# A change to a kernel

A Trainium2 kernel in raw Bass. Each change is traced through the code before it is run; then its result is given, and at the end why.

## The inputs

From the reference program:

~~~python
kernel_name = 'mk_gnn_preln_d2_gnn_r8_c2b661'
~~~

The reference program's inputs, by name, type and shape:

~~~text
x: float32 [6250, 256]
src: int32 [106250]
dst: int32 [106250]
edge_type_16: int32 [106250]
L0_gnn_W_w: float32 [256, 256]
L0_gnn_W_b: float32 [256]
L0_gnn_a: float32 [256]
L1_gnn_W_r: float32 [16, 256, 256]
L1_gnn_W0_w: float32 [256, 256]
L1_gnn_W0_b: float32 [256]
~~~

## The kernel

This version passes the check below. Parts that the changes do not touch are left out, as marked.

~~~python
from contextlib import ExitStack
import numpy as np
import concourse.bass as bass
from concourse import mybir
F32 = mybir.dt.float32
BF16 = mybir.dt.bfloat16
I32 = mybir.dt.int32
ALU = mybir.AluOpType
ACT = mybir.ActivationFunctionType
AX = mybir.AxisListType
P = 128
NODES, DIM, HEADS, HD, RELS, EDGES = 6250, 256, 2, 128, 16, 106250
TILES = -(-NODES // P)
# ... lines 14 to 17 left out
CCOL = 50
CHUNKS = ECOL // CCOL
SORTS = 2
ALLC = SORTS * CHUNKS
GRAN = 8
GCOLS = -(-(EPART * CCOL + TILES * (GRAN - 1)) // (P * GRAN))
HI = GCOLS * GRAN
SUB = 4
GROUP = SUB * P
GPG = GROUP // GRAN
UNROLL = 4
MAXGRAN = (EDGES + CHUNKS * TILES * (GRAN - 1)) // GRAN
GROUPS = (MAXGRAN + TILES * (GPG - 1)) // GPG
GROUPS = -(-GROUPS // UNROLL) * UNROLL
REGION = GROUPS * GPG + CHUNKS * GCOLS * P
PADLOC = 1000.0
BIG = float(2.0 ** 100)
SLOPE = 0.2
EPS = 1e-5
TW = 260
HW = HD + 1
TCOL = 2 * HW
class Step:
    def __init__(self, v, least, rnd):
        self.v, self.least, self.round = v, least, rnd
    def slot(self, ring):
        return self.least % ring
    def past(self, n):
        return self.least >= n
def repeat(eng, n, unroll, stages):
    lags = [lag for lag, _ in stages]
    first = -(-(max(lags) + unroll) // unroll) * unroll
    rounds = max(0, (n - first) // unroll)
    def static(j):
        for lag, fn in stages:
            if 0 <= j - lag < n:
                fn(Step(j - lag, j - lag, (j - lag) // unroll))
    for j in range(first):
        static(j)
    if rounds:
        with eng.Fori(0, rounds) as it:
            for u in range(unroll):
                for lag, fn in stages:
                    base = first + u - lag
                    fn(Step(it * unroll + base, base, it + base // unroll))
    for j in range(first + rounds * unroll, n + max(lags)):
        static(j)
def build(nc, A, out):
    ctx = ExitStack()
    with ctx:
        def sb(name, shape, dt=F32):
            return ctx.enter_context(nc.sbuf_tensor(name, shape, dt))
        def sem(name):
            return ctx.enter_context(nc.semaphore(name))
        wh_table = nc.dram_tensor("wh_table", [TILES * P, TW], F32, kind="Internal").ap()
        rel_table = nc.dram_tensor("rel_table", [TILES * P * RELS, DIM], F32, kind="Internal").ap()
        records = nc.dram_tensor("records", [SORTS * REGION, GRAN], F32, kind="Internal").ap()
        gtile_dram = nc.dram_tensor("gtile_dram", [SORTS, 3 * P], I32, kind="Internal").ap()
        X = sb("X", [P, TILES, DIM])
# ... lines 77 to 82 stand in the diff
        rstd = sb("rstd", [P, TILES])
        nbias = sb("nbias", [P, TILES])
        eps = sb("eps", [P, 1])
# ... lines 86 to 92 stand in the diff
        class Carve:
            def __init__(self, at=0):
                self.at = at
            def __call__(self, shape, dt=F32):
                n = int(np.prod(shape))
                w = n if dt in (F32, I32) else -(-n // 2)
                v = arena[:, self.at:self.at + w]
# ... lines 100 to 108 left out
        def psum(stack, name, shape, dt=F32):
            return stack.enter_context(nc.psum_tensor(name, shape, dt))
        carve = Carve()
        tile_hot = [carve([TILES, CCOL], BF16) for _ in range(2)]
        rank = [carve([TILES, CCOL]) for _ in range(2)]
        lo_hot = [carve([CCOL, P]) for _ in range(1)]
        hi_val = [carve([CCOL, HI]) for _ in range(1)]
        scan_keep = carve([TILES, CCOL], BF16)
        edge_tile = carve([SORTS, ECOL])
# ... lines 118 to 123 stand in the diff
        hbuf = [sb(f"hbuf{i}", [P, DIM]) for i in range(2)]
        hT = [sb(f"hT{i}", [P, 2, P]) for i in range(2)]
        proj = [sb(f"proj{i}", [P, TW + 2]) for i in range(2)]
        stats = sb("stats", [P, TILES, 6])
        Wx = sbe("Wx", [P, 2, TW + 2])
        abc = sbe("abc", [P, 2 * HD])
        w_in = sbe("w_in", [P, 2, DIM])
# ... lines 131 to 134 left out
        iota_i = sbe("iota_i", [P, P], I32)
        totals = [sbe(f"totals{i}", [P, TILES], BF16) for i in range(2)]
        gran_i = [sbe(f"gran_i{i}", [P, 2, TILES], I32) for i in range(2)]
        gran_f = [sbe(f"gran_f{i}", [P, 2, TILES]) for i in range(2)]
        pos_f = [sbe(f"pos_f{i}", [P, CCOL]) for i in range(2)]
        pos_i = [sbe(f"pos_i{i}", [P, 4, CCOL], I32) for i in range(2)]
        gran_n = sbe("gran_n", [P, TILES, ALLC])
# ... lines 142 to 148 stand in the diff
            pB = [psum(ps, f"pB{i}", [P, 512]) for i in range(2)]
            pC = [psum(ps, f"pC{i}", [P, 512]) for i in range(2)]
            edges_in, weights_in, x_in, zeroed = sem("edges_in"), sem("weights_in"), sem("x_in"), sem("zeroed")
            pool_c, consts, dve_c = sem("pool_c"), sem("consts"), sem("dve_c")
            x_padded, stats_done, std_done, ln_ready = (sem("x_padded"), sem("stats_done"), sem("std_done"), sem("ln_ready"))
            w_ready = sem("w_ready")
            h_ready, hT_ps, hT_ready, proj_ps, proj_ready = (sem("h_ready"), sem("hT_ps"), sem("hT_ready"),
                                                             sem("proj_ps"), sem("proj_ready"))
            proj_out = [sem(f"proj_out{i}") for i in range(2)]
            st_a = sem("st_a")
            sort_a, sort_c, sort_d = sem("sort_a"), sem("sort_c"), sem("sort_d")
            counted, ranked_in, hots, compact, packed_ready = (sem("counted"), sem("totals_ready"), sem("hots"),
                                                               sem("compact"), sem("packed_ready"))
            with nc.Block() as block:
                @block.sync
                def _(sp):
                    for n, name in enumerate(("src", "dst", "edge_type_16")):
                        sp.dma_start(edge_i[0:EPART, n, :], A[name].rearrange("(p c) -> p c", c=ECOL)).then_inc(edges_in, 16)
                    sp.wait_ge(x_padded, 1)
                    sp.dma_start(X[:, 0:FULL, :], A["x"][0:FULL * P, :].rearrange("(t p) d -> p t d", p=P)).then_inc(x_in, 16)
                    sp.dma_start(X[0:REST, FULL, :], A["x"][FULL * P:NODES, :]).then_inc(x_in, 16)
                    sp.dma_start(w_in[:, :, :], A["L0_gnn_W_w"].rearrange("(k p) n -> p k n", p=P)).then_inc(weights_in, 16)
                    sp.dma_start(abc[:, :], A["L0_gnn_a"].rearrange("(o n) -> o n", o=1).to_broadcast([P, 2 * HD])).then_inc(weights_in, 16)
                    sp.dma_start(b_in[:, :], A["L0_gnn_W_b"].rearrange("(o n) -> o n", o=1)).then_inc(weights_in, 16)
                    sp.wait_ge(x_padded, 2)
                    for s in range(SORTS):
                        rows = records[s * REGION:s * REGION + GROUPS * GPG, :].rearrange("(g r) w -> g (r w)", r=GPG)
                        for g in range(0, GROUPS, P):
                            m = min(P, GROUPS - g)
                            sp.dma_start(rows[g:g + m, :], zero[0:m, :]).then_inc(zeroed, 16)
                    def store(k):
                        sp.wait_ge(proj_ready, k.v + 1)
                        sp.dma_start(wh_table.rearrange("(t p) c -> t p c", p=P)[bass.ds(k.v, 1), :, :].rearrange("t p c -> p (t c)"),
                                     proj[k.slot(2)][:, 0:TW]).then_inc(proj_out[k.slot(2)], 16)
# ... lines 183 to 185 left out
                    sp.wait_ge(zeroed, 16 * SORTS * -(-GROUPS // P))
                @block.gpsimd
                def _(g):
                    g.iota(iota_i[:, :], pattern=[[1, P]], base=0, channel_multiplier=0).then_inc(pool_c, 1)
                    g.memset(ident[:, :], 0.0).then_inc(pool_c, 1)
# ... lines 191 to 197 left out
                def _(act):
                    act.wait_ge(stats_done, TILES)
                    act.activation(rstd[:, :], mv[:, :, 1], ACT.Sqrt, bias=eps[:, 0:1]).then_inc(std_done, 1)
                    act.wait_ge(ln_ready, 1)
                    def norm(k):
                        if k.past(2):
                            act.wait_ge(hT_ps, k.v - 1)
                        act.activation(hbuf[k.slot(2)][:, :], X[:, bass.ds(k.v, 1), :].rearrange("p t d -> p (t d)"), ACT.Relu,
                                       bias=nbias[:, bass.ds(k.v, 1)], scale=rstd[:, bass.ds(k.v, 1)]).then_inc(h_ready, 1)
# ... lines 207 to 211 left out
                    def move_proj(k):
                        act.wait_ge(proj_ps, k.v + 1)
                        if k.past(2):
                            act.wait_ge(proj_out[k.slot(2)], k.round * 16)
                        act.activation(proj[k.slot(2)][:, 0:TW], pP[k.slot(2)][:, 0:TW], ACT.Copy)
                        act.activation(SM[:, bass.ds(k.v, 1), 0:2].rearrange("p t c -> p (t c)"), pP[k.slot(2)][:, TW:TW + 2], ACT.Copy).then_inc(proj_ready, 1)
# ... lines 218 to 223 left out
                def layernorm_stats(v):
                    def one(k):
                        v.bn_stats(stats[:, bass.ds(k.v, 1), :].rearrange("p t c -> p (t c)"),
                                   X[:, bass.ds(k.v, 1), :].rearrange("p t d -> p (t d)")).then_inc(st_a, 1)
# ... lines 228 to 234 left out
                    v.scalar_tensor_tensor(nbias[:, :], mv[:, :, 0], -1.0, rstd[:, :], ALU.mult, ALU.mult).then_inc(ln_ready, 1)
                @block.vector
                def _(v):
                    n = [0]
                    def chain(ins):
                        n[0] += 1
# ... lines 241 to 247 stand in the diff
                    v.memset(one_row[:, :], 1.0)
                    v.memset(SM[:, :, 2:4], -BIG)
                    v.memset(scan_keep[:, :, :], 1.0)
                    v.memset(edge_tile[:, :, :], -1.0)
                    v.memset(edge_val[:, :, :], 0.0)
                    v.memset(Wx[:, :, :], 0.0)
                    chain(v.memset(row1[:, :], 0.0))
                    v.memset(scan_keep[:, :, 0:1], 0.0)
                    v.memset(row1[:, HD:HD + 1], 1.0)
                    v.memset(row1[:, HW + HD:HW + HD + 1], 1.0)
# ... lines 258 to 263 stand in the diff
                    chain(v.tensor_single_scalar(ints[E, 1, :], edge_i[E, 0, :], 127, ALU.bitwise_and))
                    v.tensor_copy(edge_tile[E, 0, :], ints[E, 0, :])
                    chain(v.scalar_tensor_tensor(edge_val[E, 0, :], edge_i[E, 1, :], float(P), ints[E, 1, :], ALU.mult, ALU.add))
                    chain(v.tensor_scalar(edge_val[E, 0, :], edge_val[E, 0, :], 1.0, None, ALU.add))
                    v.scalar_tensor_tensor(edge_val[E, 1, :], edge_i[E, 0, :], float(RELS), edge_i[E, 2, :], ALU.mult, ALU.add)
                    v.tensor_single_scalar(ints[E, 0, :], edge_i[E, 1, :], 7, ALU.arith_shift_right)
# ... lines 270 to 274 left out
                    for k in range(3):
                        w_rows, w_to = (w_in[:, k, :], Wx[:, k, :]) if k < 2 else (b_in[0:1, :], row1[0:1, :])
                        q = slice(0, P if k < 2 else 1)
                        for h in range(HEADS):
                            v.tensor_copy(w_to[:, h * HW:h * HW + HD], w_rows[:, h * HD:(h + 1) * HD])
                            for c, a in ((TCOL + h, HD), (TW + h, 0)):
                                chain(v.tensor_tensor_reduce(out=prod[q, :], in0=w_rows[:, h * HD:(h + 1) * HD], in1=abc[q, a:a + HD],
                                                             scale=1.0, scalar=0.0, op0=ALU.mult, op1=ALU.add,
# ... lines 283 to 286 left out
                    def count(k):
# ... lines 288 to 292 left out
                        v.tensor_tensor(tile_hot[sl], keys[:, None, :].to_broadcast([P, TILES, CCOL]),
                                        iota[:, 0:TILES, None].to_broadcast([P, TILES, CCOL]), ALU.is_equal).then_inc(sort_a, 1)
                        v.wait_ge(sort_a, 2 * k.v + 1)
                        v.tensor_tensor_scan(rank[sl].rearrange("p b t -> p (b t)"), scan_keep.rearrange("p b t -> p (b t)"),
                                             tile_hot[sl].rearrange("p b t -> p (b t)"), 0.0, ALU.mult, ALU.add).then_inc(sort_a, 1)
                        v.wait_ge(sort_a, 2 * k.v + 2)
                        v.tensor_copy(totals[sl][:, :], rank[sl][:, :, CCOL - 1]).then_inc(ranked_in, 1)
                    def place(k):
# ... lines 301 to 332 left out
                        v.tensor_tensor(hi_val[0], iota[:, None, 0:HI].to_broadcast([P, CCOL, HI]),
                                        pi[:, 3, :, None].to_broadcast([P, CCOL, HI]), ALU.is_equal).then_inc(sort_d, 1)
# ... lines 335 to 340 left out
                def _(pe):
                    pe.wait_ge(w_ready, 1)
                    def transpose_h(k):
# ... lines 344 to 346 left out
                        for j in range(2):
                            last = pe.transpose(pT[k.slot(2)][:, j, :], hbuf[k.slot(2)][:, j * P:(j + 1) * P], ident[:, :])
# ... lines 349 to 364 left out
                    def compaction(k):
# ... lines 366 to 368 left out
                        for t in range(CCOL):
                            last = pe.matmul(pC[k.slot(2)][:, 0:HI], lo_hot[0][:, t, :], hi_val[0][:, t, :], start=(t == 0), stop=(t == CCOL - 1))
                        last.then_inc(compact, 1)
                    repeat(pe, ALLC, 2, [(0, count), (1, compaction)])
        carve = Carve()
        after = carve([TILES, ALLC])
# ... lines 375 to 391 left out
        with ExitStack() as ps:
# ... lines 393 to 398 left out
            with nc.Block() as block:
                @block.gpsimd
                def _(g):
                    g.iota(gid_i, pattern=[[P, GCOLS]], base=0, channel_multiplier=1).then_inc(p2p, 1)
                    g.iota(group_i, pattern=[[P, 3]], base=0, channel_multiplier=1).then_inc(p2p, 1)
                    for s in range(SORTS):
                        g.iota(unused_i[:, s * CHUNKS:(s + 1) * CHUNKS], pattern=[[GCOLS * P, CHUNKS]],
                               base=s * REGION + GROUPS * GPG, channel_multiplier=0).then_inc(p2p, 1)
# ... lines 407 to 417 left out
                def _(act):
                    act.wait_ge(dest_ready, 1)
                    def stage(k):
                        sl = k.slot(2)
                        if k.past(2):
                            act.wait_ge(scattered[sl], k.round * (16 * GCOLS))
# ... lines 424 to 427 left out
                def _(sp):
# ... lines 429 to 432 left out
                    sp.wait_ge(gt_out, 16 * SORTS)
                    sp.dma_start(gtile[0:1, :, :], gtile_dram[:, 0:GROUPS].rearrange("(o s) g -> o s g", o=1)).then_inc(gt_in, 16)
                    sp.wait_ge(gt_in, 16)
                @block.vector
                def _(v):
# ... lines 438 to 472 left out
                    for s in range(SORTS):
                        cs = slice(s * CHUNKS, (s + 1) * CHUNKS)
                        full = [P, CHUNKS, GCOLS, TILES + 1]
                        chain(v.tensor_tensor(ge, gid[:, None, :, None].to_broadcast(full), gran_at[:, cs, None, :].to_broadcast(full), ALU.is_ge))
                        chain(v.tensor_tensor(ge, ge, delta[:, cs, None, :].to_broadcast(full), ALU.mult))
                        chain(v.tensor_reduce(dest[:, cs, :], ge, AX.X, ALU.add))
                    v.tensor_tensor(dest_i, dest, gid[:, None, :].to_broadcast([P, ALLC, GCOLS]), ALU.add).then_inc(dest_ready, 1)
# ... lines 480 to 485 stand in the diff
        QG = -(-GROUPS // P)
        rec_in = carve([SORTS, QG, GROUP])
        pk = carve([SORTS, GROUPS, SUB])
        nul = carve([GROUPS * SUB])
        qi = carve([GROUPS * SUB], I32)
        loc_i = carve([GROUPS * SUB], I32)
        rel_i = carve([GROUPS * SUB], I32)
# ... lines 493 to 495 left out
        with ExitStack() as ps:
            pR = [psum(ps, f"pR{i}", [P, SUB, P]) for i in range(2)]
            pD = [psum(ps, f"pD{i}", [P, 512]) for i in range(2)]
            rec_ld, rec_ps, rec_mv, p3, deg_hot, deg_ps, deg_add = (sem("rec_ld"), sem("rec_ps"), sem("rec_mv"), sem("p3"), sem("deg_hot"),
                                                                    sem("deg_ps"), sem("deg_add"))
            blocks = [(s, q) for s in range(SORTS) for q in range(QG)]
            with nc.Block() as block:
# ... lines 503 to 509 left out
                def _(pe):
                    pe.wait_ge(rec_ld, 16 * len(blocks))
                    for n, (s, q) in enumerate(blocks):
# ... lines 513 to 516 left out
                        for j in range(SUB):
                            last = pe.transpose(pR[n % 2][:, j, 0:m], view[:, j, :], ident[0:m, 0:m])
                        last.then_inc(rec_ps, 1)
                    def count(k):
# ... lines 521 to 523 left out
                        for c in range(SUB):
                            last = pe.matmul(pD[k.slot(2)][:, 0:RELS], node_hot[k.slot(2)][:, c, :], rel_hot[k.slot(2)][:, c, :],
                                             start=(c == 0), stop=(c == SUB - 1))
                        last.then_inc(deg_ps, 1)
                    repeat(pe, GROUPS, UNROLL, [(0, count)])
                @block.vector
                def _(v):
# ... lines 531 to 541 left out
                    for s in range(SORTS):
                        val = pk[:, s, :, :].rearrange("p g j -> p (g j)")
                        loc = slot_loc[s][:, :, :].rearrange("p g j -> p (g j)")
                        row = slot_idx[s][:, :, :].rearrange("p g j -> p (g j)")
                        v.tensor_scalar(nul, val, 0.0, PADLOC, ALU.is_equal, ALU.mult)
                        chain(v.tensor_scalar(qi, val, -1.0, 0.0, ALU.add, ALU.max))
# ... lines 548 to 553 stand in the diff
                        sl = k.slot(2)
                        if k.past(2):
                            v.wait_ge(deg_ps, k.v - 1)
                        for c in range(SUB):
                            v.tensor_scalar(node_hot[sl][:, c, :], iota[:, :], slot_loc[1][:, bass.ds(k.v, 1), c], None, ALU.is_equal)
                        v.tensor_tensor(rel_hot[sl], iota[:, None, 0:RELS].to_broadcast([P, SUB, RELS]),
                                        slot_rel[:, bass.ds(k.v, 1), :].rearrange("p g j -> p (g j)")[:, :, None].to_broadcast([P, SUB, RELS]), ALU.is_equal).then_inc(deg_hot, 1)
# ... lines 561 to 563 left out
                        if k.past(1):
                            v.wait_ge(deg_add, k.v)
                        d = deg[:, bass.ds(b, 1), :].rearrange("p t r -> p (t r)")
                        v.tensor_tensor(d, d, pD[k.slot(2)][:, 0:RELS], ALU.add).then_inc(deg_add, 1)
                    repeat(v, GROUPS, UNROLL, [(0, hot), (1, add)])
# ... lines 569 to 756 stand in the diff
            pH = [psum(ps, f"qH{i}", [P, 512]) for i in range(UNROLL)]
            w_ld, own_ready, d_c, x_c, x2_done, st2, st2_done, std2, ln2 = (sem(x) for x in (
                "w_ld", "own_ready", "d_c", "x_c", "x2_done", "st2", "st2_done", "std2", "ln2"))
            own_in = [sem(f"own_in{i}") for i in range(2)]
            own_used = sem("own_used")
            h2_ready, h2T_ps, h2T_ready, root_ps, root_add, rel_ps, w0_ps, w0_ready = (sem(x) for x in (
                "h2_ready", "h2T_ps", "h2T_ready", "root_ps", "root_add", "rel_ps", "w0_ps", "w0_ready"))
            rel_act, rel_dve = sem("rel_act"), sem("rel_dve")
            rel_st = [sem(f"rel_st{i}") for i in range(2)]
            with nc.Block() as block:
                @block.sync
                def _(sp):
# ... lines 769 to 771 left out
                    sp.dma_start(w0[:, :, :], A["L1_gnn_W0_w"].rearrange("(k p) n -> p k n", p=P)).then_inc(w_ld, 16)
# ... lines 773 to 788 left out
                def _(v):
                    den = acc[:, :, :].rearrange("p t (h w) -> p t h w", w=HW)[:, :, :, HD]
                    v.tensor_scalar(alone[:, :, :], den, 0.0, None, ALU.is_equal)
                    v.tensor_scalar(rden[:, :, :], den, 1e-30, None, ALU.max).then_inc(d_c, 1)
                    v.wait_ge(d_c, 1)
                    v.reciprocal(rden[:, :, :], rden[:, :, :]).then_inc(d_c, 1)
                    v.wait_ge(d_c, 2)
                    def residual(k):
                        t = bass.ds(k.v, 1)
                        for h in range(HEADS):
                            x = X[:, t, h * HD:(h + 1) * HD].rearrange("p t d -> p (t d)")
                            last = v.scalar_tensor_tensor(x, acc[:, t, h * HW:h * HW + HD].rearrange("p t d -> p (t d)"),
                                                          rden[:, t, h], x, ALU.mult, ALU.add)
                        last.then_inc(x_c, 1)
                        v.wait_ge(x_c, k.v + 1)
                        v.wait_ge(own_in[k.slot(2)], (k.round + 1) * 16)
                        for h in range(HEADS):
                            x = X[:, t, h * HD:(h + 1) * HD].rearrange("p t d -> p (t d)")
                            last = v.scalar_tensor_tensor(x, own[k.slot(2)][:, h * HW:h * HW + HD], alone[:, t, h], x, ALU.mult, ALU.add)
                        last.then_inc(own_used, 1)
                    def stat(k):
                        v.bn_stats(stats[:, bass.ds(k.v, 1), :].rearrange("p t c -> p (t c)"),
                                   X[:, bass.ds(k.v, 1), :].rearrange("p t d -> p (t d)")).then_inc(st2, 1)
# ... lines 812 to 820 left out
                    v.scalar_tensor_tensor(nbias[:, :], mv[:, :, 0], -1.0, rstd[:, :], ALU.mult, ALU.mult).then_inc(ln2, 1)
                    v.wait_ge(w0_ps, 1)
                    v.tensor_copy(W0T[:, :, :].rearrange("p k n -> p (k n)"), pO[0][:, :]).then_inc(w0_ready, 1)
# ... lines 824 to 841 left out
                def _(act):
# ... lines 843 to 845 left out
                    def norm(k):
                        if k.past(2):
                            act.wait_ge(h2T_ps, k.v - 1)
                        act.activation(hbuf[k.slot(2)][:, :], X[:, bass.ds(k.v, 1), :].rearrange("p t d -> p (t d)"), ACT.Relu,
                                       bias=nbias[:, bass.ds(k.v, 1)], scale=rstd[:, bass.ds(k.v, 1)]).then_inc(h2_ready, 1)
# ... lines 851 to 858 left out
                def _(pe):
                    pe.wait_ge(w_ld, 64)
                    for k in range(2):
                        for m in range(2):
                            last = pe.transpose(pO[0][:, k * DIM + m * P:k * DIM + (m + 1) * P], w0[:, m, k * P:(k + 1) * P], ident[:, :])
                    last.then_inc(w0_ps, 1)
                    pe.wait_ge(w0_ready, 1)
                    def transpose_h(k):
# ... lines 867 to 869 left out
                        for j in range(2):
                            last = pe.transpose(pT[0][:, j, :], hbuf[k.slot(2)][:, j * P:(j + 1) * P], ident[:, :])
                        last.then_inc(h2T_ps, 1)
                    def products(k):
# ... lines 874 to 880 left out
                        for j in range(8):
# ... lines 882 to 884 left out
                            for i in range(2):
                                last = pe.matmul(pH[j % 4][:, :], h[:, i, :], wr[:, i, j * 512:(j + 1) * 512], start=(i == 0), stop=(i == 1))
                            last.then_inc(rel_ps, 1)
                    repeat(pe, TILES, 2, [(0, transpose_h), (1, products)])
        carve = Carve()
# ... lines 890 to 896 left out
        with ExitStack() as ps:
# ... lines 898 to 904 left out
            with nc.Block() as block:
                @block.gpsimd
                def _(g):
                    def gather(k):
# ... lines 909 to 918 left out
                def _(act):
                    def index(k):
# ... lines 921 to 931 left out
                def _(pe):
                    def spread(k):
                        sl = k.slot(2)
                        pe.wait_ge(hot1, k.v + 1)
                        if k.past(2):
                            pe.wait_ge(ot1, k.v - 1)
                        for c in range(SUB):
                            last = pe.transpose(qX[sl][:, c, :], hot[sl][:, c, :], identb[:, :])
                        last.then_inc(hotT, 1)
                    def expand(k):
                        sl = k.slot(2)
                        b = pe.value_load(gtile[0:1, 1, bass.ds(k.v, 1)], min_val=0, max_val=TILES - 1)
                        pe.wait_ge(ot1, k.v + 1)
                        if k.past(2):
                            pe.wait_ge(w1_done, k.v - 1)
                        for c in range(SUB):
                            last = pe.matmul(qE[sl][:, c * RELS:(c + 1) * RELS], OT1[sl][:, c, :],
                                             inv_deg[:, bass.ds(b, 1), :].rearrange("p t r -> p (t r)"), start=True, stop=True)
                        last.then_inc(deg_ex, 1)
                    def aggregate(k):
# ... lines 952 to 956 left out
                        for c in range(SUB):
                            last = pe.matmul(qA[sl][:, 0:DIM], W1[sl][:, c, :], G1[k.slot(UNROLL)][:, c, :], start=(c == 0), stop=(c == SUB - 1))
# ... lines 959 to 961 left out
                def _(v):
# ... lines 963 to 971 left out
                    def weigh(k):
                        sl = k.slot(2)
                        v.wait_ge(deg_ex, k.v + 1)
                        v.wait_ge(hot1, k.v + 1)
                        if k.past(2):
                            v.wait_ge(w1_done, k.v - 1)
                        v.tensor_tensor(rprod[sl], rhot[sl], qE[sl][:, 0:SUB * RELS].rearrange("p (c r) -> p c r", r=RELS), ALU.mult).then_inc(w_c, 1)
                        v.wait_ge(w_c, 2 * k.v + 1)
                        v.tensor_reduce(wt[sl], rprod[sl], AX.X, ALU.add).then_inc(w_c, 1)
                        v.wait_ge(w_c, 2 * k.v + 2)
                        if k.past(2):
                            v.wait_ge(agg1, k.v - 1)
                        for c in range(SUB):
                            last = v.tensor_scalar(W1[sl][:, c, :], iota[:, :], slot_loc[1][:, bass.ds(k.v, 1), c], wt[sl][:, c:c + 1], ALU.is_equal, ALU.mult)
                        last.then_inc(w1_done, 1)
# ... lines 987 to 1015 left out
~~~

## The check

Each version is built for the chip and then run in the instruction-level simulator with its race detector on. The run must end, and the outputs must be finite and agree with the reference within bounds. A version can fail by a data race, a semaphore race, a deadlock, NaN or inf, wrong values, a read of memory that it has not written, or a refusal by the build. The simulator fills memory that was never written with NaN and refuses most reads of bytes that still belong to an earlier tile.

## Change 1, to the kernel above

~~~diff
--- before.py
+++ after.py
@@ -77,6 +77,7 @@
         ident = sb("ident", [P, P])
         identb = sb("identb", [P, P], BF16)
         iota = sb("iota", [P, P])
+        iotab = sb("iotab", [P, P], BF16)
         gtile = sb("gtile", [1, SORTS, GROUPS], I32)
         SM = sb("SM", [P, TILES, 4])
         mv = sb("mv", [P, TILES, 2])
@@ -86,7 +87,7 @@
         ones_row = sb("ones_row", [1, P])
         row1 = sb("row1", [1, TW + 2])
         row2 = sb("row2", [1, DIM])
-        ARENA = 25500
+        ARENA = 28200
         arena = sb("arena", [P, ARENA])
         ACCW = TILES * TCOL
         acc = arena[:, 0:ACCW].rearrange("p (t c) -> p t c", c=TCOL)
@@ -118,6 +119,7 @@
         edge_val = carve([SORTS, ECOL])
         edge_i = carve([3, ECOL], I32)
         ints = carve([2, ECOL], I32)
+        zero = carve([512])
         early = ctx.enter_context(ExitStack())
         def sbe(name, shape, dt=F32):
             return early.enter_context(nc.sbuf_tensor(name, shape, dt))
@@ -142,7 +144,6 @@
         gran_at = sbe("gran_at", [P, ALLC, TILES + 1])
         packed = sbe("packed", [P, ALLC, GCOLS, GRAN])
         one_row = sbe("one_row", [P, TILES])
-        zero = sbe("zero", [P, 512])
         with ExitStack() as ps:
             pT = [psum(ps, f"pT{i}", [P, 2, P]) for i in range(2)]
             pP = [psum(ps, f"pP{i}", [P, 512]) for i in range(2)]
@@ -241,7 +242,7 @@
                         ins.then_inc(dve_c, 1)
                         v.wait_ge(dve_c, n[0])
                     v.memset(X[:, FULL, :], 0.0).then_inc(x_padded, 1)
-                    v.memset(zero[:, :], 0.0).then_inc(x_padded, 1)
+                    v.memset(zero, 0.0).then_inc(x_padded, 1)
                     v.memset(eps[:, :], EPS)
                     v.memset(ones_row[:, :], 1.0)
                     v.memset(allone[:, :], 1.0)
@@ -258,6 +259,7 @@
                     v.wait_ge(pool_c, 5)
                     v.tensor_copy(iota[:, :], iota_i[:, :])
                     v.tensor_copy(identb[:, :], ident[:, :])
+                    v.tensor_copy(iotab[:, :], iota_i[:, :])
                     E = slice(0, EPART)
                     v.wait_ge(edges_in, 48)
                     v.tensor_single_scalar(ints[E, 0, :], edge_i[E, 0, :], 7, ALU.arith_shift_right)
@@ -480,6 +482,7 @@
         early.close()
         slot_idx = [sb(f"slot_idx{s}", [P, GROUPS, SUB], I32) for s in range(SORTS)]
         slot_loc = [sb(f"slot_loc{s}", [P, GROUPS, SUB]) for s in range(SORTS)]
+        slot_locb = [sb(f"slot_locb{s}", [P, GROUPS, SUB], BF16) for s in range(SORTS)]
         slot_rel = sb("slot_rel", [P, GROUPS, SUB])
         inv_deg = sb("inv_deg", [P, TILES, RELS])
         carve = Carve()
@@ -548,6 +551,7 @@
                         v.tensor_single_scalar(row, qi, 7, ALU.arith_shift_right)
                         chain(v.tensor_single_scalar(loc_i, qi, P - 1, ALU.bitwise_and))
                         chain(v.tensor_tensor(loc, loc_i, nul, ALU.add))
+                        v.tensor_copy(slot_locb[s][:, :, :].rearrange("p g j -> p (g j)"), loc)
                     chain(v.tensor_single_scalar(rel_i, slot_idx[1][:, :, :].rearrange("p g j -> p (g j)"), RELS - 1, ALU.bitwise_and))
                     chain(v.tensor_copy(slot_rel[:, :, :].rearrange("p g j -> p (g j)"), rel_i))
                     def hot(k):
@@ -569,188 +573,204 @@
                     v.wait_ge(deg_add, GROUPS)
                     chain(v.tensor_scalar(deg, deg, 1.0, None, ALU.max))
                     v.reciprocal(inv_deg[:, :, :], deg)
+        RING = 6
         carve = Carve(ACCW)
-        G = [carve([SUB, TW]) for _ in range(UNROLL)]
-        neg = [carve([SUB, P]) for _ in range(2)]
-        tm = [carve([HEADS, SUB, P]) for _ in range(2)]
-        OT = [carve([SUB, P]) for _ in range(2)]
-        WH = [carve([HEADS, SUB, P]) for _ in range(2)]
-        idx_ring = [sb(f"idx_ring{i}", [P, SUB], I32) for i in range(UNROLL)]
-        tmax = [sb(f"tmax{i}", [P, 2]) for i in range(2)]
-        cand = [sb(f"cand{i}", [P, 2]) for i in range(2)]
-        cand2 = [sb(f"cand2{i}", [P, 2]) for i in range(2)]
-        drop = [sb(f"drop{i}", [P, 2]) for i in range(2)]
-        fade = [sb(f"fade{i}", [P, 2]) for i in range(2)]
-        ez = [[sb(f"ez{i}{j}", [P, SUB, 2]) for j in range(4)] for i in range(2)]
-        ex = [sb(f"ex{i}", [P, SUB, 2]) for i in range(2)]
+        G = [carve([SUB, TW]) for _ in range(RING)]
+        member = [carve([SUB, P]) for _ in range(RING)]
+        other = [carve([SUB, P], BF16) for _ in range(RING)]
+        masked = [carve([HEADS, SUB, P]) for _ in range(2)]
+        weight = [carve([HEADS, SUB, P]) for _ in range(2)]
+        idx_ring = [sb(f"idx_ring{i}", [P, SUB], I32) for i in range(RING)]
+        tile_max = [sb(f"tile_max{i}", [P, HEADS]) for i in range(2)]
+        above = [sb(f"above{i}", [P, HEADS]) for i in range(2)]
+        drop = [sb(f"drop{i}", [P, HEADS]) for i in range(2)]
+        fade = [sb(f"fade{i}", [P, HEADS]) for i in range(3)]
+        z = [sb(f"z{i}", [P, SUB, HEADS]) for i in range(2)]
+        e_rec = [sb(f"e_rec{i}", [P, SUB, HEADS]) for i in range(RING)]
+        expo = [sb(f"expo{i}", [P, SUB, HEADS]) for i in range(2)]
+        DVE_MASKS = 2
         with ExitStack() as ps:
-            pX = [psum(ps, f"pX{i}", [P, HEADS, SUB, P]) for i in range(2)]
+            pX = [psum(ps, f"pX{i}", [P, SUB, P]) for i in range(3)]
             pA = [psum(ps, f"pA{i}", [P, 512]) for i in range(2)]
-            pE = [psum(ps, f"pE{i}", [P, 512]) for i in range(2)]
-            idx_ready, neg_ready, tm_ready, tmT_ps, ot_ready, m_ready, fade_ready, ex_ps, z_ready, ex_ready, w_done, agg_ps, acc_done = (
-                sem(x) for x in ("idx_ready", "neg_ready", "tm_ready", "tmT_ps", "ot_ready", "m_ready", "fade_ready", "ex_ps", "z_ready",
-                                 "ex_ready", "w_done", "agg_ps", "acc_done"))
-            b_c, c_c, a_init = sem("b_c"), sem("c_c"), sem("a_init")
-            got = [sem(f"got{i}") for i in range(UNROLL)]
+            pM = psum(ps, "pM", [P, SUB, P], BF16)
+            pS = psum(ps, "pS", [P, 512])
+            pMx = psum(ps, "pMx", [P, 512])
+            (acc_zero, idx_ready, other_ready, otherT, member_ready, s_rec, z_ready, e_ready, mask_act, mask_dve, maskedT, reduced, above_ready,
+             m_ready, drop_ready, fade_ready, m_rec, expo_ready, weight_ready, agg_ps, acc_done) = (sem(x) for x in (
+                 "acc_zero", "idx_ready", "other_ready", "otherT", "member_ready", "s_rec", "z_ready", "e_ready", "mask_act", "mask_dve",
+                 "maskedT", "reduced", "above_ready", "m_ready", "drop_ready", "fade_ready", "m_rec", "expo_ready", "weight_ready",
+                 "agg_ps", "acc_done"))
+            got = [sem(f"got{i}") for i in range(RING)]
             with nc.Block() as block:
                 @block.gpsimd
                 def _(g):
                     def gather(k):
-                        sl = k.slot(UNROLL)
+                        sl = k.slot(RING)
                         g.wait_ge(idx_ready, k.v + 1)
-                        if k.past(UNROLL):
-                            g.wait_ge(agg_ps, k.v - (UNROLL - 1))
+                        if k.past(RING):
+                            g.wait_ge(agg_ps, k.v - (RING - 1))
                         g.nop(nofuse=True)
                         for c in range(SUB):
                             g.indirect_dma_start(G[sl][:, c, :], None, wh_table,
                                                  bass.IndirectOffsetOnAxis(ap=idx_ring[sl][:, c:c + 1], axis=0)).then_inc(got[sl], 16)
-                    repeat(g, GROUPS, UNROLL, [(0, gather)])
+                    repeat(g, GROUPS, RING, [(0, gather)])
                 @block.scalar
                 def _(act):
                     def index(k):
-                        sl = k.slot(UNROLL)
-                        if k.past(UNROLL):
+                        sl = k.slot(RING)
+                        if k.past(RING):
                             act.wait_ge(got[sl], k.round * (16 * SUB))
                         act.copy(idx_ring[sl][:, :], slot_idx[0][:, bass.ds(k.v, 1), :].rearrange("p g j -> p (g j)")).then_inc(idx_ready, 1)
+                    def weigh(k):
+                        act.wait_ge(expo_ready, k.v + 1)
+                        if k.past(2):
+                            act.wait_ge(agg_ps, k.v - 1)
+                        for h in range(HEADS):
+                            for c in range(SUB):
+                                last = act.activation(weight[k.slot(2)][:, h, c, :], other[k.slot(RING)][:, c, :], ACT.Exp,
+                                                      bias=expo[k.slot(2)][:, c, h:h + 1], scale=-BIG)
+                        last.then_inc(weight_ready, 1)
                     def fades(k):
-                        act.wait_ge(m_ready, k.v + 1)
-                        if k.past(2):
-                            act.wait_ge(acc_done, k.v - 1)
-                        act.activation(fade[k.slot(2)][:, :], drop[k.slot(2)][:, :], ACT.Exp).then_inc(fade_ready, 1)
-                    def exps(k):
-                        act.wait_ge(z_ready, k.v + 1)
-                        if k.past(2):
-                            act.wait_ge(w_done, k.v - 1)
-                        act.activation(ex[k.slot(2)][:, :, :], ez[k.slot(2)][3][:, :, :], ACT.Exp).then_inc(ex_ready, 1)
+                        act.wait_ge(drop_ready, k.v + 1)
+                        if k.past(3):
+                            act.wait_ge(acc_done, k.v - 2)
+                        act.activation(fade[k.slot(3)][:, :], drop[k.slot(2)][:, :], ACT.Exp).then_inc(fade_ready, 1)
                     def mask(k):
-                        sl = k.slot(2)
-                        act.wait_ge(neg_ready, k.v + 1)
-                        act.wait_ge(got[k.slot(UNROLL)], (k.round + 1) * (16 * SUB))
-                        if k.past(2):
-                            act.wait_ge(tmT_ps, k.v - 1)
-                        for c in range(SUB):
-                            for h in range(HEADS):
-                                last = act.activation(tm[sl][:, h, c, :], neg[sl][:, c, :], ACT.Identity,
-                                                      bias=G[k.slot(UNROLL)][:, c, TCOL + h:TCOL + h + 1])
-                        last.then_inc(tm_ready, 1)
-                    repeat(act, GROUPS, UNROLL, [(0, index), (3, mask), (4, fades), (4, exps)])
+                        act.wait_ge(e_ready, k.v + 1)
+                        if k.past(2):
+                            act.wait_ge(maskedT, k.v - 1)
+                        for n in range(DVE_MASKS, HEADS * SUB):
+                            h, c = divmod(n, SUB)
+                            last = act.activation(masked[k.slot(2)][:, h, c, :], other[k.slot(RING)][:, c, :], ACT.Identity,
+                                                  bias=e_rec[k.slot(RING)][:, c, h:h + 1], scale=-BIG)
+                        last.then_inc(mask_act, 1)
+                    repeat(act, GROUPS, RING, [(0, index), (7, weigh), (6, fades), (4, mask)])
                 @block.tensor
                 def _(pe):
-                    def spread(k):
-                        sl = k.slot(2)
-                        pe.wait_ge(tm_ready, k.v + 1)
-                        if k.past(2):
-                            pe.wait_ge(ot_ready, k.v - 1)
+                    def transpose_other(k):
+                        pe.wait_ge(other_ready, k.v + 1)
+                        if k.past(1):
+                            pe.wait_ge(member_ready, k.v)
+                        for c in range(SUB):
+                            last = pe.transpose(pM[:, c, :], other[k.slot(RING)][:, c, :], identb[:, :])
+                        last.then_inc(otherT, 1)
+                    def expand(k, first, to, ready):
+                        b = pe.value_load(gtile[0:1, 0, bass.ds(k.v, 1)], min_val=0, max_val=TILES - 1)
+                        pe.wait_ge(ready, k.v + 1)
+                        for c in range(SUB):
+                            last = pe.matmul(to[:, HEADS * c:HEADS * (c + 1)], member[k.slot(RING)][:, c, :],
+                                             SM[:, bass.ds(b, 1), first:first + HEADS].rearrange("p t c -> p (t c)"), start=True, stop=True)
+                        return last
+                    def expand_s(k):
+                        if k.past(1):
+                            pe.wait_ge(z_ready, k.v)
+                        expand(k, 0, pS, member_ready).then_inc(s_rec, 1)
+                    def expand_m(k):
+                        if k.past(1):
+                            pe.wait_ge(expo_ready, k.v)
+                        expand(k, HEADS, pMx, m_ready).then_inc(m_rec, 1)
+                    def transpose_masked(k):
+                        pe.wait_ge(mask_act, k.v + 1)
+                        pe.wait_ge(mask_dve, k.v + 1)
                         for h in range(HEADS):
+                            if k.past(2 - h):
+                                pe.wait_ge(reduced, HEADS * k.v + h - 2)
                             for c in range(SUB):
-                                last = pe.transpose(pX[sl][:, h, c, :], tm[sl][:, h, c, :], ident[:, :])
-                        last.then_inc(tmT_ps, 1)
-                    def expand(k):
-                        sl = k.slot(2)
-                        b = pe.value_load(gtile[0:1, 0, bass.ds(k.v, 1)], min_val=0, max_val=TILES - 1)
-                        pe.wait_ge(ot_ready, k.v + 1)
-                        pe.wait_ge(m_ready, k.v + 1)
-                        if k.past(2):
-                            pe.wait_ge(z_ready, k.v - 1)
-                        for c in range(SUB):
-                            last = pe.matmul(pE[sl][:, 4 * c:4 * c + 4], OT[sl][:, c, :], SM[:, bass.ds(b, 1), :].rearrange("p t c -> p (t c)"),
-                                             start=True, stop=True)
-                        last.then_inc(ex_ps, 1)
+                                last = pe.transpose(pX[(HEADS * k.least + h) % 3][:, c, :], masked[k.slot(2)][:, h, c, :], ident[:, :])
+                        last.then_inc(maskedT, 1)
                     def aggregate(k):
                         sl = k.slot(2)
-                        pe.wait_ge(w_done, k.v + 1)
+                        pe.wait_ge(weight_ready, k.v + 1)
+                        pe.wait_ge(got[k.slot(RING)], (k.round + 1) * (16 * SUB))
                         if k.past(2):
                             pe.wait_ge(acc_done, k.v - 1)
                         for h in range(HEADS):
                             for c in range(SUB):
-                                last = pe.matmul(pA[sl][:, h * HW:(h + 1) * HW], WH[sl][:, h, c, :],
-                                                 G[k.slot(UNROLL)][:, c, h * HW:(h + 1) * HW], start=(c == 0), stop=(c == SUB - 1))
+                                last = pe.matmul(pA[sl][:, h * HW:(h + 1) * HW], weight[sl][:, h, c, :],
+                                                 G[k.slot(RING)][:, c, h * HW:(h + 1) * HW], start=(c == 0), stop=(c == SUB - 1))
                         last.then_inc(agg_ps, 1)
-                    repeat(pe, GROUPS, UNROLL, [(0, spread), (1, expand), (2, aggregate)])
+                    repeat(pe, GROUPS, RING, [(5, transpose_masked), (2, transpose_other), (6, expand_m), (3, expand_s), (7, aggregate)])
                 @block.vector
                 def _(v):
-                    v.memset(arena[:, 0:ACCW], 0.0).then_inc(a_init, 1)
-                    v.wait_ge(a_init, 1)
-                    def hide(k):
-                        sl = k.slot(2)
-                        if k.past(2):
-                            v.wait_ge(tm_ready, k.v - 1)
-                        for c in range(SUB):
-                            last = v.tensor_scalar(neg[sl][:, c, :], iota[:, :], slot_loc[0][:, bass.ds(k.v, 1), c], -BIG, ALU.not_equal, ALU.mult)
-                        last.then_inc(neg_ready, 1)
-                    def maxima(k):
-                        sl = k.slot(2)
-                        b = v.value_load(gtile[0:1, 0, bass.ds(k.v, 1)], min_val=0, max_val=TILES - 1)
-                        v.wait_ge(tmT_ps, k.v + 1)
-                        v.tensor_reduce(tmax[sl][:, :], pX[sl][:, :, :, :].rearrange("p h c e -> p h (c e)"), AX.X, ALU.max).then_inc(b_c, 1)
-                        if k.past(2):
-                            v.wait_ge(ex_ps, k.v - 1)
-                        v.tensor_scalar(OT[sl], pX[sl][:, 0, :, :], -BIG / 2, None, ALU.is_gt).then_inc(ot_ready, 1)
-                        S = SM[:, bass.ds(b, 1), 0:2].rearrange("p t c -> p (t c)")
-                        M = SM[:, bass.ds(b, 1), 2:4].rearrange("p t c -> p (t c)")
-                        v.wait_ge(b_c, 4 * k.v + 1)
-                        v.tensor_tensor(cand[sl][:, :], tmax[sl][:, :], S, ALU.add).then_inc(b_c, 1)
-                        v.wait_ge(b_c, 4 * k.v + 2)
-                        v.scalar_tensor_tensor(cand2[sl][:, :], cand[sl][:, :], SLOPE, cand[sl][:, :], ALU.mult, ALU.max).then_inc(b_c, 1)
-                        v.wait_ge(b_c, 4 * k.v + 3)
+                    v.memset(arena[:, 0:ACCW], 0.0).then_inc(acc_zero, 1)
+                    v.wait_ge(acc_zero, 1)
+                    full = [P, SUB, P]
+                    def tile_register(k):
+                        return v.value_load(gtile[0:1, 0, bass.ds(k.v, 1)], min_val=0, max_val=TILES - 1)
+                    def others(k):
+                        if k.past(RING):
+                            v.wait_ge(weight_ready, k.v - (RING - 1))
+                        v.tensor_tensor(other[k.slot(RING)], iotab[:, None, :].to_broadcast(full),
+                                        slot_locb[0][:, bass.ds(k.v, 1), :].rearrange("p g j -> p (g j)")[:, :, None].to_broadcast(full),
+                                        ALU.not_equal).then_inc(other_ready, 1)
+                    def members(k):
+                        v.wait_ge(otherT, k.v + 1)
+                        if k.past(RING):
+                            v.wait_ge(m_rec, k.v - (RING - 1))
+                        v.tensor_scalar(member[k.slot(RING)], pM[:, :, :], -1.0, 1.0, ALU.mult, ALU.add).then_inc(member_ready, 1)
+                    def score(k):
+                        v.wait_ge(s_rec, k.v + 1)
+                        v.wait_ge(got[k.slot(RING)], (k.round + 1) * (16 * SUB))
+                        v.tensor_tensor(z[k.slot(2)][:, :, :], G[k.slot(RING)][:, :, TCOL:TCOL + HEADS],
+                                        pS[:, 0:HEADS * SUB].rearrange("p (c h) -> p c h", h=HEADS), ALU.add).then_inc(z_ready, 1)
+                    def leaky(k):
+                        v.wait_ge(z_ready, k.v + 1)
+                        v.scalar_tensor_tensor(e_rec[k.slot(RING)][:, :, :], z[k.slot(2)][:, :, :], SLOPE, z[k.slot(2)][:, :, :],
+                                               ALU.mult, ALU.max).then_inc(e_ready, 1)
+                    def mask(k):
+                        v.wait_ge(e_ready, k.v + 1)
+                        if k.past(2):
+                            v.wait_ge(maskedT, k.v - 1)
+                        for n in range(DVE_MASKS):
+                            h, c = divmod(n, SUB)
+                            last = v.tensor_scalar(masked[k.slot(2)][:, h, c, :], other[k.slot(RING)][:, c, :], -BIG,
+                                                   e_rec[k.slot(RING)][:, c, h:h + 1], ALU.mult, ALU.add)
+                        last.then_inc(mask_dve, 1)
+                    def reduce(k):
+                        v.wait_ge(maskedT, k.v + 1)
+                        for h in range(HEADS):
+                            v.tensor_reduce(tile_max[k.slot(2)][:, h:h + 1], pX[(HEADS * k.least + h) % 3][:, :, :].rearrange("p c e -> p (c e)"),
+                                            AX.X, ALU.max).then_inc(reduced, 1)
+                    def running(k):
+                        b = tile_register(k)
+                        M = SM[:, bass.ds(b, 1), HEADS:2 * HEADS].rearrange("p t c -> p (t c)")
+                        v.wait_ge(reduced, HEADS * (k.v + 1))
                         if k.past(1):
                             v.wait_ge(m_ready, k.v)
-                        v.tensor_tensor(tmax[sl][:, :], cand2[sl][:, :], M, ALU.max).then_inc(b_c, 1)
-                        v.wait_ge(b_c, 4 * k.v + 4)
+                            v.wait_ge(m_rec, k.v)
+                        v.tensor_tensor(above[k.slot(2)][:, :], M, tile_max[k.slot(2)][:, :], ALU.subtract).then_inc(above_ready, 1)
+                        v.tensor_tensor(M, M, tile_max[k.slot(2)][:, :], ALU.max).then_inc(m_ready, 1)
+                    def drops(k):
+                        v.wait_ge(above_ready, k.v + 1)
                         if k.past(2):
                             v.wait_ge(fade_ready, k.v - 1)
-                        v.tensor_tensor(drop[sl][:, :], M, tmax[sl][:, :], ALU.subtract).then_inc(c_m, 1)
-                        if k.past(1):
-                            v.wait_ge(ex_ps, k.v)
-                        v.wait_ge(c_m, k.v + 1)
-                        v.tensor_tensor(M, cand2[sl][:, :], M, ALU.max).then_inc(m_ready, 1)
-                    def exponents(k):
-                        sl = k.slot(2)
-                        t = G[k.slot(UNROLL)][:, :, TCOL:TCOL + 2]
-                        e = pE[sl][:, 0:4 * SUB].rearrange("p (c w) -> p c w", w=4)
-                        z = ez[sl]
-                        v.wait_ge(ex_ps, k.v + 1)
-                        v.wait_ge(got[k.slot(UNROLL)], (k.round + 1) * (16 * SUB))
-                        v.tensor_tensor(z[0][:, :, :], t, e[:, :, 0:2], ALU.add).then_inc(c_c, 1)
-                        v.wait_ge(c_c, 3 * k.v + 1)
-                        v.scalar_tensor_tensor(z[1][:, :, :], z[0][:, :, :], SLOPE, z[0][:, :, :], ALU.mult, ALU.max).then_inc(c_c, 1)
-                        v.wait_ge(c_c, 3 * k.v + 2)
-                        v.tensor_tensor(z[2][:, :, :], z[1][:, :, :], e[:, :, 2:4], ALU.subtract).then_inc(c_c, 1)
-                        v.wait_ge(c_c, 3 * k.v + 3)
-                        if k.past(2):
-                            v.wait_ge(ex_ready, k.v - 1)
-                        v.tensor_scalar(z[3][:, :, :], z[2][:, :, :], 0.0, None, ALU.min).then_inc(z_ready, 1)
-                    def weigh(k):
-                        sl = k.slot(2)
-                        v.wait_ge(ex_ready, k.v + 1)
-                        if k.past(2):
-                            v.wait_ge(agg_ps, k.v - 1)
-                        for h in range(HEADS):
-                            for c in range(SUB):
-                                last = v.tensor_scalar(WH[sl][:, h, c, :], iota[:, :], slot_loc[0][:, bass.ds(k.v, 1), c],
-                                                       ex[sl][:, c, h:h + 1], ALU.is_equal, ALU.mult)
-                        last.then_inc(w_done, 1)
+                        v.tensor_scalar(drop[k.slot(2)][:, :], above[k.slot(2)][:, :], 0.0, None, ALU.min).then_inc(drop_ready, 1)
+                    def exponent(k):
+                        v.wait_ge(m_rec, k.v + 1)
+                        if k.past(2):
+                            v.wait_ge(weight_ready, k.v - 1)
+                        v.tensor_tensor(expo[k.slot(2)][:, :, :], e_rec[k.slot(RING)][:, :, :],
+                                        pMx[:, 0:HEADS * SUB].rearrange("p (c h) -> p c h", h=HEADS), ALU.subtract).then_inc(expo_ready, 1)
                     def add(k):
-                        sl = k.slot(2)
-                        b = v.value_load(gtile[0:1, 0, bass.ds(k.v, 1)], min_val=0, max_val=TILES - 1)
+                        b = tile_register(k)
                         v.wait_ge(agg_ps, k.v + 1)
                         v.wait_ge(fade_ready, k.v + 1)
                         if k.past(1):
                             v.wait_ge(acc_done, k.v)
                         for h in range(HEADS):
                             a = acc[:, bass.ds(b, 1), h * HW:(h + 1) * HW].rearrange("p t c -> p (t c)")
-                            last = v.scalar_tensor_tensor(a, a, fade[sl][:, h:h + 1], pA[sl][:, h * HW:(h + 1) * HW], ALU.mult, ALU.add)
+                            last = v.scalar_tensor_tensor(a, a, fade[k.slot(3)][:, h:h + 1], pA[k.slot(2)][:, h * HW:(h + 1) * HW], ALU.mult, ALU.add)
                         last.then_inc(acc_done, 1)
-                    c_m = sem("c_m")
-                    repeat(v, GROUPS, UNROLL, [(3, maxima), (0, hide), (3, exponents), (4, add), (3, weigh)])
+                    repeat(v, GROUPS, RING, [(6, reduce), (2, others), (6, running), (4, score), (3, members), (6, drops), (4, leaky),
+                                             (8, add), (6, exponent), (4, mask)])
         carve = Carve(ACCW)
         wr = carve([2, RELS * DIM])
         rel_out = [arena[:, 0:RELS * DIM], arena[:, RELS * DIM:2 * RELS * DIM]]
-        W0T = sb("W0T", [P, 2, DIM])
-        w0 = sb("w0", [P, 2, DIM])
-        own = [sb(f"own{i}", [P, TW]) for i in range(2)]
-        rden = sb("rden", [P, TILES, HEADS])
-        alone = sb("alone", [P, TILES, HEADS])
+        W0T = carve([2, DIM])
+        w0 = carve([2, DIM])
+        own = [carve([TW]) for _ in range(2)]
+        rden = carve([TILES, HEADS])
+        alone = carve([TILES, HEADS])
         with ExitStack() as ps:
             pT = [psum(ps, f"qT{i}", [P, 2, P]) for i in range(1)]
             pO = [psum(ps, f"qO{i}", [P, 512]) for i in range(1)]
~~~

### Trace

1. Hunks in order.
 - `iotab` is a new bf16 [P,P] tensor.
 - `ARENA` goes from 25500 to 28200 words.
 - `zero` moves from its own tensor into the first carve.
 - `iotab` is filled from `iota_i`.
 - `slot_locb` (two bf16 tensors) is added and filled from `loc`.
 - The edge pass is rewritten: `RING = 6`, new rings, three `pX` banks, two `pA`, one each of `pM`, `pS`, `pMx`, new semaphores and new stage lags.
 - `W0T`, `w0`, `own`, `rden`, `alone` move into the arena after `wr`.

2. First carve. The inputs fit EPART 125, ECOL 850, CHUNKS 17, ALLC 34, GCOLS 7, HI 56 (lines 14 to 17 are left out, but 125*850 = 106250 and `CHUNKS = ECOL // CCOL`). Words: tile_hot 2450, rank 4900, lo_hot 6400, hi_val 2800, scan_keep 1225, edge_tile 1700, edge_val 1700, edge_i 2550, ints 1700, together 25425. `zero` ends at 25937, under 28200. It is written by `v.memset(zero, 0.0).then_inc(x_padded, 1)`. SP reads it after `sp.wait_ge(x_padded, 2)`, and SP waits for all of `zeroed` before the block ends. Closed.

3. Edge carve. ACCW is 49*258 = 12642. G adds 6240, member 3072, other 1536, masked 2048, weight 2048, ending at 27586. The later carve is 12642+8192+512+512+520+98+98 = 22574. `rel_out` takes words 0 to 8191, clear of the moved tensors.

4. SBUF total. Does the larger arena overflow? GROUPS is 268. Persistent bytes: X 50176; ident, identb, iota, iotab 1536; gtile 2144; SM, mv, rstd, nbias, eps 1572; ones_row, row1, row2 2584; arena 112800; hbuf, hT, proj, stats 7368. Sum 178180.
 The printed early tensors are Wx 2096, abc 1024, w_in 2048, iota_i 512, totals 196, gran_i 784, gran_f 784, pos_f 400, pos_i 1600, gran_n 6664, gran_at 6800, packed 7616, one_row 196, making 30720 and a total of 208900. Lines 131 to 134 hide b_in, prod and similar; three kilobytes would still fit about 208 KiB, the usable figure in the Trainium skill's SBUF page.
 Later: 178180 + slot tensors 8576+8576+4288+4288 + inv_deg 3136 = 207044, plus under 1 KiB of small rings. It fits on the printed lines, narrowly, with hidden tensors unverified.

5. PSUM. Three `pX` of 2 KiB, two `pA`, `pS`, `pMx`, and `pM` of 1 KiB make eight banks if `pM` gets a bank to itself. The first block's 1 KiB `pT` pair with six more tensors agrees with that count. `pM` is a bf16 transpose output of bf16 input, with contiguous runs of 128, as the PSUM page of the Trainium skill permits.

6. Does 6 break `repeat`, since 268 is not a multiple of 6? For the vector engine max lag is 8, so first = 18, rounds = 41, and the loop covers 18 to 263; the tail runs 264 to 275 statically. `least` differs from the value by a multiple of 6, so slots modulo 6, 3 and 2 hold, and `(HEADS * k.least + h) % 3` moves by 12 per round. Closed.

7. `pX` reuse. Item n = 2k+h uses bank n%3, last used by n-3, so it needs `reduced` >= n-2, which is `HEADS * k.v + h - 2`. Item 2 waits for nothing. Item 3 (k=1, h=1) waits for 1; item 4 waits for 2. A middle k=100 waits 198 and 199; the last, k=267, waits 532 and 533. Correct.

8. Deadlock. At vector step j, `reduce(j-6)` needs PE step j-1, whose masks came from step j-2. `score(j-4)` needs `expand_s(j-4)` from PE step j-1, fed by `members(j-4)` at vector step j-1. `members(j-3)` needs `transpose_other(j-3)` at PE step j-1, which needs `member_ready` for j-4, also vector step j-1.
 `exponent(j-6)` needs `expand_m(j-6)` in PE step j. Ahead of it there, `transpose_masked(j-5)` needs the first reduction of j-6, and `transpose_other(j-2)` needs `others(j-2)` and `members(j-3)`; all three precede exponent at step j. `add(j-8)` needs PE step j-1 and ACT step j-1, whose `weigh(j-8)` needs exponent at vector step j-2. ACT `fades(j-6)` follows `drops(j-6)`; its `acc_done` wait covers j-9. No cycle. Start-up skips the missing stages.

9. Ring reuse.
 - `other`: the writer waits for `weight_ready >= k-5`, so weigh k-6 is over, and its masks and transpose precede that through `maskedT` and `otherT`.
 - `member`: `m_rec >= k-5`. `expand_s` k-6 is earlier on PE, whose matmuls complete in program order by the TensorE page.
 - `G`: gather waits for aggregate k-6; score k-6 precedes it causally.
 - `e_rec`: k-6 is read by exponent at vector step k, before leaky at k+4, and its completion comes back to VectorE through `expo_ready`, weigh and `weight_ready`; ACT's reads precede `maskedT`.
 - `masked` and `weight` wait for `maskedT` and `agg_ps` of k-2.
 - `fade` has three slots and waits for `acc_done` >= k-2.
 - `pM`, `pS`, `pMx` wait respectively for member, z and expo of k-1.

10. `running`: `above` reads M, then the next instruction overwrites M with no wait; the old code waited on `c_m`. Is that a race? Both are on VectorE, with no wait or explicit drain between them; the later op also streams M, in place. The measured hazard on the VectorE page is a read after a write, and here the read comes first. The read of M is ordered after the previous write by `v.wait_ge(m_ready, k.v)`, and PE's read by `m_rec`. `drops` waits for `above_ready`. Likely no failure follows.

11. Semaphores. `got[sl]` receives 64 per round. `index` waits for the previous round before new offsets are published, so rounds cannot mix in one slot. Every other count has one producer engine; `mask_act` and `mask_dve` are split.

12. Values. 0 to 127 and the pad 1000 are exact in bf16, and `not_equal` gives 0 or 1. `member` is 1 minus the transpose, [node, record], right as lhsT for SM columns 0:2 and 2:4. Masking gives e or -2^100. Nodes absent from a group give tile_max -BIG, so M is unchanged and the drop is min(BIG or 0, 0) = 0. A first edge gives exp(-BIG) = 0 times a zero accumulator. Padded records give exp(-BIG+e) = 0. Dropping the old min with 0 is harmless because M already includes e.

13. Moved late tensors. `w0` and `own` are filled by DMA in a later block; previous gathers were all waited for through `got` in aggregate. `W0T` is written by the copy with `w0_ready`, `rden` and `alone` by the first vector lines. Lines 890 to 896 are left out, but the printed final-phase lines read none of the five.

14. Weighing: no ordering, count or value fault stands. The riskiest new access is the overwrite of M after `above`; the `m_ready`/`m_rec` waits stand before both and cover only the groups up to k-1. A further doubt is SBUF room in hidden lines. The forecast is a pass.

Verdict before the run: it passes the check (chance of passing: 82 in 100).

### Result

The version passed the check.

## Why change 1 passed

A near version failed with a data race:

~~~text
PsumBankConflict: PSUM bank conflict (core 0): DVE READ(pS) and the earlier PE WRITE(pS) both use PSUM bank 7, partitions 0-31, and nothing orders them: the earlier instruction is PE instruction #3165 and engine DVE is only synchronized with PE instructions through #3161.
Prior Instruction I-3276 :  PE Matmult out=[dt.float32@pS_set+6:[[512, 128], [1, 2]]] in=[dt.float32@SM_set:R[PE_tmp_3271][[196, 128], [1, 2]], dt.float32@arena_set+20802:[[28200, 128], [1, 128]]] start_tensor_calc=True stop_tensor_calc=True tile_size=(128, 128) tile_position=(0, 0)  update:S[s_rec]++1
[cut]
~~~

From that version to this one (the hunks that bear on the fault; one other is left out):

~~~diff
--- before.py
+++ after.py
@@ -591,8 +591,9 @@
         DVE_MASKS = 2
         with ExitStack() as ps:
-            pX = [psum(ps, f"pX{i}", [P, HEADS, SUB, P]) for i in range(2)]
+            pX = [psum(ps, f"pX{i}", [P, SUB, P]) for i in range(3)]
             pA = [psum(ps, f"pA{i}", [P, 512]) for i in range(2)]
             pM = psum(ps, "pM", [P, SUB, P], BF16)
             pS = psum(ps, "pS", [P, 512])
+            pMx = psum(ps, "pMx", [P, 512])
             (acc_zero, idx_ready, other_ready, otherT, member_ready, s_rec, z_ready, e_ready, mask_act, mask_dve, maskedT, reduced, above_ready,
              m_ready, drop_ready, fade_ready, m_rec, expo_ready, weight_ready, agg_ps, acc_done) = (sem(x) for x in (
@@ -654,27 +655,27 @@
                             last = pe.transpose(pM[:, c, :], other[k.slot(RING)][:, c, :], identb[:, :])
                         last.then_inc(otherT, 1)
-                    def expand(k, first, width, to, ready):
+                    def expand(k, first, to, ready):
                         b = pe.value_load(gtile[0:1, 0, bass.ds(k.v, 1)], min_val=0, max_val=TILES - 1)
                         pe.wait_ge(ready, k.v + 1)
                         for c in range(SUB):
-                            last = pe.matmul(pS[:, to + HEADS * c:to + HEADS * (c + 1)], member[k.slot(RING)][:, c, :],
-                                             SM[:, bass.ds(b, 1), first:first + width].rearrange("p t c -> p (t c)"), start=True, stop=True)
+                            last = pe.matmul(to[:, HEADS * c:HEADS * (c + 1)], member[k.slot(RING)][:, c, :],
+                                             SM[:, bass.ds(b, 1), first:first + HEADS].rearrange("p t c -> p (t c)"), start=True, stop=True)
                         return last
                     def expand_s(k):
                         if k.past(1):
                             pe.wait_ge(z_ready, k.v)
-                        expand(k, 0, HEADS, 0, member_ready).then_inc(s_rec, 1)
+                        expand(k, 0, pS, member_ready).then_inc(s_rec, 1)
                     def expand_m(k):
                         if k.past(1):
                             pe.wait_ge(expo_ready, k.v)
-                        expand(k, HEADS, HEADS, HEADS * SUB, m_ready).then_inc(m_rec, 1)
+                        expand(k, HEADS, pMx, m_ready).then_inc(m_rec, 1)
                     def transpose_masked(k):
                         pe.wait_ge(mask_act, k.v + 1)
                         pe.wait_ge(mask_dve, k.v + 1)
-                        if k.past(2):
-                            pe.wait_ge(reduced, k.v - 1)
                         for h in range(HEADS):
+                            if k.past(2 - h):
+                                pe.wait_ge(reduced, HEADS * k.v + h - 2)
                             for c in range(SUB):
-                                last = pe.transpose(pX[k.slot(2)][:, h, c, :], masked[k.slot(2)][:, h, c, :], ident[:, :])
+                                last = pe.transpose(pX[(HEADS * k.least + h) % 3][:, c, :], masked[k.slot(2)][:, h, c, :], ident[:, :])
                         last.then_inc(maskedT, 1)
                     def aggregate(k):
@@ -748,5 +751,5 @@
                             v.wait_ge(weight_ready, k.v - 1)
                         v.tensor_tensor(expo[k.slot(2)][:, :, :], e_rec[k.slot(RING)][:, :, :],
-                                        pS[:, HEADS * SUB:2 * HEADS * SUB].rearrange("p (c h) -> p c h", h=HEADS), ALU.subtract).then_inc(expo_ready, 1)
+                                        pMx[:, 0:HEADS * SUB].rearrange("p (c h) -> p c h", h=HEADS), ALU.subtract).then_inc(expo_ready, 1)
                     def add(k):
                         b = tile_register(k)
~~~

The easiest place to break is the pair of expansions. In one PE step `expand_m` runs for group j-6 and then `expand_s` for group j-3. `exponent(j-6)` waits for `m_rec` and an older `weight_ready`, and `expand_s` waits for `z_ready` of its own predecessor and for `member_ready`, both raised before exponent on the vector engine, so nothing orders exponent's read against the `expand_s` that follows `expand_m`. What keeps this right is `pMx = psum(ps, "pMx", [P, 512])`: the read goes to `pMx[:, 0:HEADS * SUB]` and the writes to `pS`, in different banks.

The near version put both in `pS`, at columns 0 to 7 and 8 to 15. Its message names PE #3165, a matmul at `pS_set+6` that updates `s_rec`: the last of `expand_s`. DVE was synchronized through #3161, four PE instructions earlier, which fits the last matmul of `expand_m`. The message as printed does not show the DVE instruction, but only `score` and `exponent` read `pS`, and `score` is ordered against every `expand_s` by `s_rec` and `z_ready`, so it is `exponent`.

The rule is per bank, not per address. It comes from the message ("both use PSUM bank 7 ... nothing orders them"), and the Trainium skill's PSUM page agrees: such a pair collides even at disjoint columns. Harm from the near version on a chip is expected from that page, not run.

Room for the extra bank comes from `pX`, cut from four banks to three: 3+2+1+1+1 = 8.

The trace in hindsight. The forecast was right. Step 9 bears on it, with `pS` and `pMx` each waiting for their own reader of group k-1, which is enough here only because the two are in different banks. Step 5 listed the two as separate banks but did not say that `exponent` and the following `expand_s` need that separation. Step 14 ranked the overwrite of M instead, a same-engine pair.

Step 4 rested on unprinted early tensors: 208900 bytes counted against about 212,800 leaves about 3,900. Step 13 rested on left-out lines for the fill of `own` and for part of the last phase. The pass settles, for the build and simulator, the space, the eight banks and the overwrite of M after `above`; the chip was not run.

To carry over. When a rewrite packs two small matmul results for different readers into one PSUM tile, check that each reader is ordered against the matmuls of the other result too, because conflicts go by bank (and quadrant) and not by column; otherwise keep the results in separate banks.
